# A change to a kernel

A Trainium2 kernel in raw Bass. Each change is traced through the code before it is run; then its result is given, and at the end why.

## The inputs

The reference program's inputs, by name, type and shape:

~~~text
r_bottom_output: float32 [2048, 128]
ids: int32 [2048, 26]
tbl_0: float32 [1000, 128]
tbl_1: float32 [1250, 128]
tbl_2: float32 [1250, 128]
tbl_3: float32 [1250, 128]
tbl_4: float32 [1250, 128]
tbl_5: float32 [1000, 128]
tbl_6: float32 [1250, 128]
tbl_7: float32 [1000, 128]
tbl_8: float32 [1250, 128]
tbl_9: float32 [125000, 128]
tbl_10: float32 [12500, 128]
tbl_11: float32 [1000, 128]
tbl_12: float32 [1250, 128]
tbl_13: float32 [1000, 128]
tbl_14: float32 [1000, 128]
tbl_15: float32 [1000, 128]
tbl_16: float32 [12500, 128]
tbl_17: float32 [1250, 128]
tbl_18: float32 [1000, 128]
tbl_19: float32 [12500, 128]
tbl_20: float32 [1250, 128]
tbl_21: float32 [12500, 128]
tbl_22: float32 [1250, 128]
tbl_23: float32 [1000, 128]
tbl_24: float32 [12500, 128]
tbl_25: float32 [1000, 128]
W_top1: float32 [479, 512]
b_top1: float32 [512]
W_top2: float32 [512, 256]
b_top2: float32 [256]
W_top3: float32 [256, 1]
~~~

## The kernel

This version passes the check below.

~~~python
from contextlib import ExitStack
import numpy as np
import concourse.bass as bass
from concourse import mybir
F32 = mybir.dt.float32
F16 = mybir.dt.float16
BF16 = mybir.dt.bfloat16
I32 = mybir.dt.int32
ALU = mybir.AluOpType
ACT = mybir.ActivationFunctionType
P = 128
BATCH = 2048
D = 128
NTAB = 26
NF = NTAB + 1
FP = 32
TILES = BATCH // P
TB = 2
BLOCKS = TILES // TB
NB = TB * P
S = 4
Q = P // S
QB = TB * Q
UQ = 8
UNITS = Q // UQ
K = (NF - 1) // 2
FC = 9
PC = FC * K
NC = NF // FC
GW = NF + K
H1, H2 = 512, 256
V = 1000
VP = 125
VC = V // VP
SPLIT = 3
ONEHOT = [0, 5, 7, 11, 13]
X = len(ONEHOT)
GATHERED = [f for f in range(NTAB) if f not in ONEHOT]
NG = len(GATHERED)
ORDER = [0] + [f + 1 for f in GATHERED] + [f + 1 for f in ONEHOT]
def cut(total, sizes):
    out, at = [], 0
    for n in sizes:
        out.append(range(at, at + n))
        at += n
    assert at == total
    return out
ROWS = cut(NG + 1, [4] * (NG // 4) + [NG + 1 - 4 * (NG // 4)])
PICKS = [range(NG + 1 + r.start, NG + 1 + r.stop) for r in cut(X, [4, X - 4])]
NR = len(ROWS)
STEPS = [("pick", 0, 0), ("gram", 1), ("rows", 0, 0), ("rows", 0, 1), ("pick", 0, 1), ("rows", 0, 2),
         ("pick", 1, 0)] + [("rows", 0, k) for k in range(3, NR)] \
    + [("pick", 1, 1), ("gram", 0), ("rows", 1, 0), ("rows", 1, 1), ("dense", 0), ("dense", 1), ("rows", 1, 2),
       ("dense", 2), ("dense", 3), ("rows", 1, 3), ("dense", 4), ("dense", 5), ("dense", 6)] \
    + [("rows", 1, k) for k in range(4, NR)]
GROUP_AT = {step: n for n, step in enumerate(s for s in STEPS if s[0] in ("pick", "rows"))}
GROUPS = len(GROUP_AT)
assert GROUPS % 2 == 0
ROWS_END = [GROUP_AT["rows", t, NR - 1] + 1 for t in range(TB)]
PICKS_END = [GROUP_AT["pick", t, 1] + 1 for t in range(TB)]
TILE_START = [min(n for s, n in GROUP_AT.items() if s[1] == t) for t in range(TB)]
TILE_END = [max(n for s, n in GROUP_AT.items() if s[1] == t) + 1 for t in range(TB)]
MLP = 7
def pair_rows():
    rows = []
    for f in range(NF):
        for k in range(1, K + 1):
            a, b = sorted((ORDER[f], ORDER[(f + k) % NF]))
            rows.append(a * NF - a * (a + 1) // 2 + b - a - 1)
    return rows
def wait(eng, sem, value):
    if isinstance(value, int) and value <= 0:
        return
    eng.wait_ge(sem, value)
def tower(nc, bottom, idx_rows, idx_cols, tables, w1p, w1b, b1, w2, b2, w3, consts, out):
    with ExitStack() as ctx:
        def sb(name, shape, dt=F32):
            return ctx.enter_context(nc.sbuf_tensor(name, shape, dt))
        def sem(name):
            return ctx.enter_context(nc.semaphore(name))
        const = sb("const", [P, P + VC])
        ident = const[:, 0:P]
        w1p_sb = sb("w1p_sb", [PC, NC, H1])
        w1b_sb = sb("w1b_sb", [P, H1])
        w2_sb = sb("w2_sb", [P, H1 // P, H2])
        w3_sb = sb("w3_sb", [P, H2 // P])
        b1_sb = sb("b1_sb", [P, H1 // P])
        b2_sb = sb("b2_sb", [P, H2 // P])
        parts = sb("parts", [VP, X, SPLIT, VC, D], BF16)
        raw = [sb(f"raw{n}", [VP, VC, D]) for n in range(2)]
        idx = [sb(f"idx{t}", [P, NG], I32) for t in range(TB)]
        rows = [sb(f"rows{t}", [P, NG + 1, D]) for t in range(TB)]
        ids32 = [sb(f"ids32_{t}", [P, X * P], I32) for t in range(TB)]
        ids16 = [sb(f"ids16_{t}", [P, X * P], F16) for t in range(TB)]
        onehot = [sb(f"onehot{t}", [VP, VC, X * P], BF16) for t in range(TB)]
        feat = [sb(f"feat{t}", [P, Q, S, FP]) for t in range(TB)]
        gram = sb("gram", [P, NF, QB])
        pairs = sb("pairs", [PC, NC, S, QB])
        botT = sb("botT", [P, S, TB, Q])
        h1 = sb("h1", [P, H1 // P, NB])
        h2 = sb("h2", [P, H2 // P, NB])
        y = sb("y", [1, BLOCKS, NB])
        scratch = nc.dram_tensor("scratch", (BLOCKS, P, GW, QB), F32, kind="Internal").ap()
        turn_ps = ctx.enter_context(nc.psum_tensor("turn_ps", [P, 2, 4, P], F32))
        gram_ps = ctx.enter_context(nc.psum_tensor("gram_ps", [P, 2, UQ, P], F32))
        mlp_ps = ctx.enter_context(nc.psum_tensor("mlp_ps", [P, 2, 512], F32))
        const_in = sem("const_in")
        weights_in = sem("weights_in")
        raw_in = [sem(f"raw_in{n}") for n in range(2)]
        part_hi = sem("part_hi")
        rest_hi = sem("rest_hi")
        part_mid = sem("part_mid")
        part_lo = sem("part_lo")
        pad_zero = sem("pad_zero")
        idx_in = [sem(f"idx_in{t}") for t in range(TB)]
        bottom_in = [sem(f"bottom_in{t}") for t in range(TB)]
        ids_in = [sem(f"ids_in{t}") for t in range(TB)]
        gathered = [[sem(f"gathered{t}_{k}") for k in range(len(ROWS))] for t in range(TB)]
        tile_open = sem("tile_open")
        group_done = sem("group_done")
        group_out = sem("group_out")
        ids_fp16 = sem("ids_fp16")
        onehot_done = sem("onehot_done")
        unit_done = sem("unit_done")
        unit_out = sem("unit_out")
        gram_stored = sem("gram_stored")
        pairs_in = [sem(f"pairs_in{c}") for c in range(NC)]
        bot_done = sem("bot_done")
        mlp_done = sem("mlp_done")
        mlp_out = sem("mlp_out")
        y_stored = sem("y_stored")
        block = ctx.enter_context(nc.Block())
        @block.sync
        def _(sp):
            def load_tile(b, t):
                T = TB * b + t
                wait(sp, group_done, GROUPS * (b - 1) + ROWS_END[t])
                sp.dma_start(idx[t][:, :], idx_rows[T]).then_inc(idx_in[t], 16)
                sp.dma_start(rows[t][:, 0, :], bottom[T]).then_inc(bottom_in[t], 16)
                wait(sp, ids_fp16, T - 1)
                sp.dma_start(ids32[t][:, :], idx_cols[T].to_broadcast((P, X * P))).then_inc(ids_in[t], 16)
            def turn_gram(b):
                sp.wait_ge(unit_out, TB * UNITS * (b + 1))
                sp.dma_start(scratch[b, :, 0:NF, :], gram[:, :, :]).then_inc(gram_stored, 16)
                sp.dma_start(scratch[b, :, NF:GW, :], gram[:, 0:K, :]).then_inc(gram_stored, 16)
                sp.wait_ge(gram_stored, 2 * 16 * (b + 1))
                sp.wait_ge(bot_done, b + 1)
                for c in range(NC):
                    for s in range(S):
                        flat = scratch[b, s * FP:(s + 1) * FP, :, :].rearrange("f g q -> (f g) q")
                        at = FC * c * (GW + 1) + 1
                        src = flat[at:at + FC * (GW + 1), :].rearrange("(f g) n -> f g n", g=GW + 1)[:, 0:K, :]
                        sp.dma_start(pairs[:, c, s, :], src).then_inc(pairs_in[c], 16)
            def store_y(first, end):
                sp.wait_ge(mlp_out, MLP * end)
                sp.dma_start(out[:, first:end, :], y[:, first:end, :]).then_inc(y_stored, 16)
            sp.dma_start(const[:, :], consts).then_inc(const_in, 16)
            load_tile(0, 0)
            def load_raw(x):
                wait(sp, part_lo, x - 1)
                sp.dma_start(raw[x % 2][:, :, :], tables[ONEHOT[x]].rearrange("(c p) d -> p c d", p=VP))\
                    .then_inc(raw_in[x % 2], 16)
            load_raw(0)
            load_raw(1)
            load_tile(0, 1)
            for dst, src in ((w1p_sb, w1p), (w1b_sb, w1b), (w2_sb, w2), (w3_sb, w3), (b1_sb, b1), (b2_sb, b2)):
                sp.dma_start(dst[:], src).then_inc(weights_in, 16)
            for x in range(2, X):
                load_raw(x)
            load_tile(1, 0)
            with sp.Fori(1, BLOCKS - 1) as i:
                load_tile(i, 1)
                turn_gram(i - 1)
                load_tile(i + 1, 0)
            load_tile(BLOCKS - 1, 1)
            turn_gram(BLOCKS - 2)
            turn_gram(BLOCKS - 1)
            store_y(0, BLOCKS - 1)
            store_y(BLOCKS - 1, BLOCKS)
            sp.wait_ge(y_stored, 16 * 2)
        @block.gpsimd
        def _(pool):
            def gather_tile(b, t):
                pool.wait_ge(idx_in[t], 16 * (b + 1))
                wait(pool, group_done, GROUPS * (b - 1) + ROWS_END[t])
                pool.sem_inc(tile_open, 1)
                for k, group in enumerate(ROWS):
                    for j in group:
                        if j == 0:
                            continue
                        pool.indirect_dma_start(
                            rows[t][:, j, :], None, tables[GATHERED[j - 1]],
                            bass.IndirectOffsetOnAxis(ap=idx[t][:, j - 1:j], axis=0)).then_inc(gathered[t][k], 16)
            for t in range(TB):
                gather_tile(0, t)
            with pool.Fori(1, BLOCKS) as i:
                for t in range(TB):
                    gather_tile(i, t)
        @block.tensor
        def _(pe):
            def group_slot(b, n):
                wait(pe, group_out, GROUPS * b + n - 1)
            def turn_rows(b, t, k):
                n = GROUP_AT["rows", t, k]
                group_slot(b, n)
                if k == 0:
                    pe.wait_ge(bottom_in[t], 16 * (b + 1))
                loads = len([j for j in ROWS[k] if j])
                pe.wait_ge(gathered[t][k], 16 * loads * (b + 1))
                for a, j in enumerate(ROWS[k]):
                    last = pe.transpose(turn_ps[:, n % 2, a, :], rows[t][:, j, :], ident)
                last.then_inc(group_done, 1)
            def pick_rows(b, t, g):
                n = GROUP_AT["pick", t, g]
                group_slot(b, n)
                pe.wait_ge(onehot_done, TB * b + t + 1)
                for a, j in enumerate(PICKS[g]):
                    x = j - NG - 1
                    if isinstance(b, int) and t == 0:
                        pe.wait_ge(part_lo, x + 1)
                    for c in range(VC):
                        for m in range(SPLIT):
                            last = pe.matmul(turn_ps[:, n % 2, a, :], parts[:, x, m, c, :],
                                             onehot[t][:, c, x * P:(x + 1) * P],
                                             start=(c == 0 and m == 0), stop=(c == VC - 1 and m == SPLIT - 1))
                last.then_inc(group_done, 1)
            def gram_unit(b, t, u):
                T = TB * b + t
                if u == 0:
                    pe.wait_ge(group_out, GROUPS * b + TILE_END[t])
                wait(pe, unit_out, UNITS * T + u - 1)
                for r in range(UQ):
                    q = u * UQ + r
                    last = pe.matmul(gram_ps[:, u % 2, r, 0:S * NF], feat[t][:, q, :, :],
                                     feat[t][:, q, :, 0:NF], start=(r % 4 == 0), stop=True,
                                     skip_group_check=True)
                last.then_inc(unit_done, 1)
            def dense(b, j):
                if j == 0:
                    pe.wait_ge(bot_done, b + 1)
                    if isinstance(b, int) and b == 0:
                        pe.wait_ge(weights_in, 16 * 6)
                if j >= 2:
                    pe.wait_ge(mlp_out, MLP * b + (1, 2, 4, 4, 6)[j - 2])
                if j < 4:
                    cols = slice(j * P, (j + 1) * P)
                    pe.matmul(mlp_ps[:, j % 2, 0:NB], w1b_sb[:, cols],
                              botT[:, :, :, :].rearrange("d s t q -> d (s t q)"), start=True, stop=False)
                    for c in range(NC):
                        if j == 0:
                            pe.wait_ge(pairs_in[c], 16 * S * (b + 1))
                        last = pe.matmul(mlp_ps[:, j % 2, 0:NB], w1p_sb[:, c, cols],
                                         pairs[:, c, :, :].rearrange("p s q -> p (s q)"),
                                         start=False, stop=(c == NC - 1))
                elif j < 6:
                    cols = slice((j - 4) * P, (j - 3) * P)
                    for c in range(4):
                        last = pe.matmul(mlp_ps[:, j % 2, 0:NB], w2_sb[:, c, cols], h1[:, c, :],
                                         start=(c == 0), stop=(c == 3))
                else:
                    for c in range(2):
                        last = pe.matmul(mlp_ps[0:1, 0, 0:NB], w3_sb[:, c:c + 1], h2[:, c, :],
                                         start=(c == 0), stop=(c == 1))
                last.then_inc(mlp_done, 1)
            def block_steps(b):
                for step in STEPS:
                    if step[0] == "pick":
                        pick_rows(b, *step[1:])
                    elif step[0] == "rows":
                        turn_rows(b, *step[1:])
                    elif step[0] == "gram" and step[1] == 0:
                        for u in range(UNITS):
                            gram_unit(b, 0, u)
                    elif isinstance(b, int) and b == 0:
                        continue
                    elif step[0] == "gram":
                        for u in range(UNITS):
                            gram_unit(b - 1, 1, u)
                    else:
                        dense(b - 1, step[1])
            pe.wait_ge(const_in, 16)
            pe.wait_ge(pad_zero, TB)
            block_steps(0)
            with pe.Fori(1, BLOCKS) as i:
                block_steps(i)
            for u in range(UNITS):
                gram_unit(BLOCKS - 1, 1, u)
            for j in range(MLP):
                dense(BLOCKS - 1, j)
        @block.scalar
        def _(act):
            def group_copy(b, kind, t, k):
                n = GROUP_AT[kind, t, k]
                group = ROWS[k] if kind == "rows" else PICKS[k]
                act.wait_ge(group_done, GROUPS * b + n + 1)
                if n == TILE_START[t]:
                    wait(act, unit_done, UNITS * (TB * (b - 1) + t + 1))
                    wait(act, bot_done, b)
                act.activation(feat[t][:, :, :, group.start:group.stop].rearrange("d q s f -> d f s q"),
                               turn_ps[:, n % 2, 0:len(group), :].rearrange("d f (s q) -> d f s q", s=S),
                               ACT.Copy).then_inc(group_out, 1)
            def bottom_copy(b):
                act.wait_ge(group_out, GROUPS * (b + 1))
                for t in range(TB):
                    last = act.activation(botT[:, :, t, :], feat[t][:, :, :, 0].rearrange("d q s -> d s q"), ACT.Copy)
                last.then_inc(bot_done, 1)
            def dense_copy(b, j):
                act.wait_ge(mlp_done, MLP * b + j + 1)
                if j < 4:
                    last = act.activation(h1[:, j, :], mlp_ps[:, j % 2, 0:NB], ACT.Relu, bias=b1_sb[:, j:j + 1])
                elif j < 6:
                    last = act.activation(h2[:, j - 4, :], mlp_ps[:, j % 2, 0:NB], ACT.Relu,
                                          bias=b2_sb[:, j - 4:j - 3])
                else:
                    last = act.activation(y[0:1, b, :].rearrange("p (t s q) -> p s t q", s=S, t=TB),
                                          mlp_ps[0:1, 0, 0:NB].rearrange("p (s t q) -> p s t q", s=S, t=TB), ACT.Copy)
                last.then_inc(mlp_out, 1)
            def block_steps(b):
                for step in STEPS:
                    if step[0] in ("pick", "rows"):
                        group_copy(b, *step)
                    elif step[0] == "dense" and not (isinstance(b, int) and b == 0):
                        dense_copy(b - 1, step[1])
                bottom_copy(b)
            for x in range(X):
                act.wait_ge(raw_in[x % 2], 16 * (x // 2 + 1))
                act.activation(parts[:, x, 0, :, :], raw[x % 2][:, :, :], ACT.Copy).then_inc(part_hi, 1)
                act.wait_ge(rest_hi, x + 1)
                act.activation(parts[:, x, 1, :, :], raw[x % 2][:, :, :], ACT.Copy).then_inc(part_mid, 1)
            act.wait_ge(weights_in, 16 * 6)
            block_steps(0)
            with act.Fori(1, BLOCKS) as i:
                block_steps(i)
            for j in range(MLP):
                dense_copy(BLOCKS - 1, j)
        @block.vector
        def _(dve):
            def onehots(b, t):
                dve.wait_ge(ids_in[t], 16 * (b + 1))
                dve.tensor_copy(ids16[t][:, :], ids32[t][:, :]).then_inc(ids_fp16, 1)
                dve.wait_ge(ids_fp16, TB * b + t + 1)
                wait(dve, group_done, GROUPS * (b - 1) + PICKS_END[t])
                for c in range(VC):
                    last = dve.tensor_scalar(onehot[t][:, c, :], ids16[t][0:VP, :], const[0:VP, P + c:P + c + 1],
                                             None, ALU.is_equal)
                last.then_inc(onehot_done, 1)
            def gram_copy(T, t):
                if t == 0:
                    wait(dve, gram_stored, 16 * T)
                for u in range(UNITS):
                    dve.wait_ge(unit_done, UNITS * T + u + 1)
                    at = t * Q + u * UQ
                    for s in range(S):
                        last = dve.tensor_copy(
                            gram[s * FP:(s + 1) * FP, :, at:at + UQ].rearrange("p g q -> p q g"),
                            gram_ps[s * FP:(s + 1) * FP, u % 2, :, s * NF:(s + 1) * NF])
                    last.then_inc(unit_out, 1)
            for t in range(TB):
                dve.memset(feat[t][:, :, :, NF:FP], 0.0).then_inc(pad_zero, 1)
            dve.wait_ge(const_in, 16)
            for x in range(X):
                dve.wait_ge(part_hi, x + 1)
                dve.tensor_tensor(raw[x % 2][:, :, :], raw[x % 2][:, :, :], parts[:, x, 0, :, :],
                                  ALU.subtract).then_inc(rest_hi, 1)
                dve.wait_ge(part_mid, x + 1)
                dve.wait_ge(rest_hi, x + 1)
                dve.tensor_tensor(parts[:, x, 2, :, :], raw[x % 2][:, :, :], parts[:, x, 1, :, :],
                                  ALU.subtract).then_inc(part_lo, 1)
                if x == 1:
                    onehots(0, 0)
            onehots(0, 1)
            gram_copy(0, 0)
            with dve.Fori(1, BLOCKS) as i:
                onehots(i, 0)
                gram_copy(2 * i - 1, 1)
                onehots(i, 1)
                gram_copy(2 * i, 0)
            gram_copy(TILES - 1, 1)
def kernel(**inputs):
    import concourse.bacc as bacc
    from concourse.bass_utils import run_bass_kernel_spmd
    nc = bacc.Bacc("TRN2", target_bir_lowering=False, num_devices=1)
    arrays = {}
    def given(name, a):
        a = np.ascontiguousarray(a)
        arrays[name] = a
        return nc.dram_tensor(name, a.shape, mybir.dt.from_np(a.dtype), kind="ExternalInput").ap()
    ids = np.asarray(inputs["ids"])
    w1 = np.asarray(inputs["W_top1"])
    npairs = NF * K
    bottom = given("bottom", np.asarray(inputs["r_bottom_output"]).reshape(TILES, P, D))
    idx_rows = given("idx_rows", ids[:, GATHERED].reshape(TILES, P, NG))
    idx_cols = given("idx_cols", ids[:, ONEHOT].reshape(TILES, P, X).transpose(0, 2, 1).reshape(TILES, 1, X * P))
    tables = [given(f"tbl_{f}", inputs[f"tbl_{f}"]) for f in range(NTAB)]
    w1p = given("w1p", w1[pair_rows()].reshape(NC, PC, H1).transpose(1, 0, 2))
    w1b = given("w1b", w1[npairs:])
    b1 = given("b1", np.asarray(inputs["b_top1"]).reshape(H1 // P, P).T)
    w2 = given("w2", np.asarray(inputs["W_top2"]).reshape(H1 // P, P, H2).transpose(1, 0, 2))
    b2 = given("b2", np.asarray(inputs["b_top2"]).reshape(H2 // P, P).T)
    w3 = given("w3", np.asarray(inputs["W_top3"]).reshape(H2 // P, P).T)
    consts = np.zeros((P, P + VC), np.float32)
    consts[:, 0:P] = np.eye(P)
    consts[:, P:] = np.arange(P)[:, None] + VP * np.arange(VC)[None, :]
    consts = given("consts", consts)
    out = nc.dram_tensor("out", (1, BLOCKS, NB), F32, kind="ExternalOutput").ap()
    tower(nc, bottom, idx_rows, idx_cols, tables, w1p, w1b, b1, w2, b2, w3, consts, out)
    r = run_bass_kernel_spmd(nc, [arrays], core_ids=[0])
    return r.results[0]["out"].reshape(BATCH, 1)
~~~

## The check

Each version is built for the chip and then run in the instruction-level simulator with its race detector on. The run must end, and the outputs must be finite and agree with the reference within bounds. A version can fail by a data race, a semaphore race, a deadlock, NaN or inf, wrong values, a read of memory that it has not written, or a refusal by the build. The simulator fills memory that was never written with NaN and refuses most reads of bytes that still belong to an earlier tile. The race detector takes semaphore waits and drains, with what follows from them, as order. Queue order serves between TensorE's matmuls and transposes, except in the row-tile case below; on another engine it does not order a compute instruction's write after an earlier compute instruction's read, whatever the distance. It also counts as data races, when nothing orders them, two engines on one PSUM bank and 32-partition quadrant, reads included; two matmuls from different row tiles of one tiling mode into one bank and quadrant; and two Pool instructions in which different Q7 cores both read or both write the same 16 partitions, the cores being counted from each operand's start partition. A wait on an engine's compute instruction covers its earlier compute instructions. Most reads of SBUF or PSUM bytes last written under another tensor's name are refused, padding included.

## Change 1, to the kernel above

~~~diff
--- before.py
+++ after.py
@@ -48,16 +48,15 @@
 ROWS = cut(NG + 1, [4] * (NG // 4) + [NG + 1 - 4 * (NG // 4)])
 PICKS = [range(NG + 1 + r.start, NG + 1 + r.stop) for r in cut(X, [4, X - 4])]
 NR = len(ROWS)
-STEPS = [("pick", 0, 0), ("gram", 1), ("rows", 0, 0), ("rows", 0, 1), ("pick", 0, 1), ("rows", 0, 2),
+STEPS = [("pick", 0, 1), ("gram", 1), ("pick", 0, 0), ("rows", 0, 0), ("rows", 0, 1), ("rows", 0, 2),
          ("pick", 1, 0)] + [("rows", 0, k) for k in range(3, NR)] \
-    + [("pick", 1, 1), ("gram", 0), ("rows", 1, 0), ("rows", 1, 1), ("dense", 0), ("dense", 1), ("rows", 1, 2),
-       ("dense", 2), ("dense", 3), ("rows", 1, 3), ("dense", 4), ("dense", 5), ("dense", 6)] \
-    + [("rows", 1, k) for k in range(4, NR)]
+    + [("pick", 1, 1), ("gram", 0), ("rows", 1, 0), ("dense", 1), ("rows", 1, 1), ("rows", 1, 2), ("dense", 2),
+       ("rows", 1, 3), ("dense", 3)] + [("rows", 1, k) for k in range(4, NR)]
 GROUP_AT = {step: n for n, step in enumerate(s for s in STEPS if s[0] in ("pick", "rows"))}
 GROUPS = len(GROUP_AT)
 assert GROUPS % 2 == 0
 ROWS_END = [GROUP_AT["rows", t, NR - 1] + 1 for t in range(TB)]
-PICKS_END = [GROUP_AT["pick", t, 1] + 1 for t in range(TB)]
+PICKS_END = [max(GROUP_AT["pick", t, g] for g in range(2)) + 1 for t in range(TB)]
 TILE_START = [min(n for s, n in GROUP_AT.items() if s[1] == t) for t in range(TB)]
 TILE_END = [max(n for s, n in GROUP_AT.items() if s[1] == t) + 1 for t in range(TB)]
 MLP = 7
@@ -103,7 +102,7 @@
         scratch = nc.dram_tensor("scratch", (BLOCKS, P, GW, QB), F32, kind="Internal").ap()
         turn_ps = ctx.enter_context(nc.psum_tensor("turn_ps", [P, 2, 4, P], F32))
         gram_ps = ctx.enter_context(nc.psum_tensor("gram_ps", [P, 2, UQ, P], F32))
-        mlp_ps = ctx.enter_context(nc.psum_tensor("mlp_ps", [P, 2, 512], F32))
+        mlp_ps = ctx.enter_context(nc.psum_tensor("mlp_ps", [P, 2, 2, NB], F32))
         const_in = sem("const_in")
         weights_in = sem("weights_in")
         raw_in = [sem(f"raw_in{n}") for n in range(2)]
@@ -136,9 +135,9 @@
                 T = TB * b + t
                 wait(sp, group_done, GROUPS * (b - 1) + ROWS_END[t])
                 sp.dma_start(idx[t][:, :], idx_rows[T]).then_inc(idx_in[t], 16)
-                sp.dma_start(rows[t][:, 0, :], bottom[T]).then_inc(bottom_in[t], 16)
                 wait(sp, ids_fp16, T - 1)
                 sp.dma_start(ids32[t][:, :], idx_cols[T].to_broadcast((P, X * P))).then_inc(ids_in[t], 16)
+                sp.dma_start(rows[t][:, 0, :], bottom[T]).then_inc(bottom_in[t], 16)
             def turn_gram(b):
                 sp.wait_ge(unit_out, TB * UNITS * (b + 1))
                 sp.dma_start(scratch[b, :, 0:NF, :], gram[:, :, :]).then_inc(gram_stored, 16)
@@ -154,13 +153,13 @@
             def store_y(first, end):
                 sp.wait_ge(mlp_out, MLP * end)
                 sp.dma_start(out[:, first:end, :], y[:, first:end, :]).then_inc(y_stored, 16)
-            sp.dma_start(const[:, :], consts).then_inc(const_in, 16)
-            load_tile(0, 0)
             def load_raw(x):
                 wait(sp, part_lo, x - 1)
                 sp.dma_start(raw[x % 2][:, :, :], tables[ONEHOT[x]].rearrange("(c p) d -> p c d", p=VP))\
                     .then_inc(raw_in[x % 2], 16)
+            load_tile(0, 0)
             load_raw(0)
+            sp.dma_start(const[:, :], consts).then_inc(const_in, 16)
             load_raw(1)
             load_tile(0, 1)
             for dst, src in ((w1p_sb, w1p), (w1b_sb, w1b), (w2_sb, w2), (w3_sb, w3), (b1_sb, b1), (b2_sb, b2)):
@@ -235,33 +234,37 @@
                                      feat[t][:, q, :, 0:NF], start=(r % 4 == 0), stop=True,
                                      skip_group_check=True)
                 last.then_inc(unit_done, 1)
-            def dense(b, j):
-                if j == 0:
+            def dense(b, layer):
+                if layer == 1:
                     pe.wait_ge(bot_done, b + 1)
                     if isinstance(b, int) and b == 0:
                         pe.wait_ge(weights_in, 16 * 6)
-                if j >= 2:
-                    pe.wait_ge(mlp_out, MLP * b + (1, 2, 4, 4, 6)[j - 2])
-                if j < 4:
-                    cols = slice(j * P, (j + 1) * P)
-                    pe.matmul(mlp_ps[:, j % 2, 0:NB], w1b_sb[:, cols],
-                              botT[:, :, :, :].rearrange("d s t q -> d (s t q)"), start=True, stop=False)
+                    for j in range(4):
+                        pe.matmul(mlp_ps[:, j // 2, j % 2, :], w1b_sb[:, j * P:(j + 1) * P],
+                                  botT[:, :, :, :].rearrange("d s t q -> d (s t q)"),
+                                  start=(j % 2 == 0), stop=False, skip_group_check=True)
                     for c in range(NC):
-                        if j == 0:
-                            pe.wait_ge(pairs_in[c], 16 * S * (b + 1))
-                        last = pe.matmul(mlp_ps[:, j % 2, 0:NB], w1p_sb[:, c, cols],
-                                         pairs[:, c, :, :].rearrange("p s q -> p (s q)"),
-                                         start=False, stop=(c == NC - 1))
-                elif j < 6:
-                    cols = slice((j - 4) * P, (j - 3) * P)
-                    for c in range(4):
-                        last = pe.matmul(mlp_ps[:, j % 2, 0:NB], w2_sb[:, c, cols], h1[:, c, :],
-                                         start=(c == 0), stop=(c == 3))
+                        pe.wait_ge(pairs_in[c], 16 * S * (b + 1))
+                        for j in range(4):
+                            last = pe.matmul(mlp_ps[:, j // 2, j % 2, :], w1p_sb[:, c, j * P:(j + 1) * P],
+                                             pairs[:, c, :, :].rearrange("p s q -> p (s q)"),
+                                             start=False, stop=(c == NC - 1), skip_group_check=True)
+                            if c == NC - 1:
+                                last.then_inc(mlp_done, 1)
+                elif layer == 2:
+                    for j in range(2):
+                        for c in range(4):
+                            if j == 0:
+                                pe.wait_ge(mlp_out, MLP * b + max(2, c + 1))
+                            last = pe.matmul(mlp_ps[:, j, 0, :], w2_sb[:, c, j * P:(j + 1) * P], h1[:, c, :],
+                                             start=(c == 0), stop=(c == 3))
+                        last.then_inc(mlp_done, 1)
                 else:
                     for c in range(2):
-                        last = pe.matmul(mlp_ps[0:1, 0, 0:NB], w3_sb[:, c:c + 1], h2[:, c, :],
+                        pe.wait_ge(mlp_out, MLP * b + 5 + c)
+                        last = pe.matmul(mlp_ps[0:1, 0, 0, :], w3_sb[:, c:c + 1], h2[:, c, :],
                                          start=(c == 0), stop=(c == 1))
-                last.then_inc(mlp_done, 1)
+                    last.then_inc(mlp_done, 1)
             def block_steps(b):
                 for step in STEPS:
                     if step[0] == "pick":
@@ -285,8 +288,8 @@
                 block_steps(i)
             for u in range(UNITS):
                 gram_unit(BLOCKS - 1, 1, u)
-            for j in range(MLP):
-                dense(BLOCKS - 1, j)
+            for layer in (1, 2, 3):
+                dense(BLOCKS - 1, layer)
         @block.scalar
         def _(act):
             def group_copy(b, kind, t, k):
@@ -304,17 +307,20 @@
                 for t in range(TB):
                     last = act.activation(botT[:, :, t, :], feat[t][:, :, :, 0].rearrange("d q s -> d s q"), ACT.Copy)
                 last.then_inc(bot_done, 1)
-            def dense_copy(b, j):
-                act.wait_ge(mlp_done, MLP * b + j + 1)
-                if j < 4:
-                    last = act.activation(h1[:, j, :], mlp_ps[:, j % 2, 0:NB], ACT.Relu, bias=b1_sb[:, j:j + 1])
-                elif j < 6:
-                    last = act.activation(h2[:, j - 4, :], mlp_ps[:, j % 2, 0:NB], ACT.Relu,
-                                          bias=b2_sb[:, j - 4:j - 3])
-                else:
-                    last = act.activation(y[0:1, b, :].rearrange("p (t s q) -> p s t q", s=S, t=TB),
-                                          mlp_ps[0:1, 0, 0:NB].rearrange("p (s t q) -> p s t q", s=S, t=TB), ACT.Copy)
-                last.then_inc(mlp_out, 1)
+            def dense_copy(b, layer):
+                for j in {1: range(4), 2: range(4, 6), 3: range(6, 7)}[layer]:
+                    act.wait_ge(mlp_done, MLP * b + (j // 2 * 2 + 2 if layer == 1 else j + 1))
+                    if layer == 1:
+                        last = act.activation(h1[:, j, :], mlp_ps[:, j // 2, j % 2, :], ACT.Relu,
+                                              bias=b1_sb[:, j:j + 1])
+                    elif layer == 2:
+                        last = act.activation(h2[:, j - 4, :], mlp_ps[:, j - 4, 0, :], ACT.Relu,
+                                              bias=b2_sb[:, j - 4:j - 3])
+                    else:
+                        last = act.activation(y[0:1, b, :].rearrange("p (t s q) -> p s t q", s=S, t=TB),
+                                              mlp_ps[0:1, 0, 0, :].rearrange("p (s t q) -> p s t q", s=S, t=TB),
+                                              ACT.Copy)
+                    last.then_inc(mlp_out, 1)
             def block_steps(b):
                 for step in STEPS:
                     if step[0] in ("pick", "rows"):
@@ -331,8 +337,8 @@
             block_steps(0)
             with act.Fori(1, BLOCKS) as i:
                 block_steps(i)
-            for j in range(MLP):
-                dense_copy(BLOCKS - 1, j)
+            for layer in (1, 2, 3):
+                dense_copy(BLOCKS - 1, layer)
         @block.vector
         def _(dve):
             def onehots(b, t):
@@ -358,6 +364,7 @@
             for t in range(TB):
                 dve.memset(feat[t][:, :, :, NF:FP], 0.0).then_inc(pad_zero, 1)
             dve.wait_ge(const_in, 16)
+            onehots(0, 0)
             for x in range(X):
                 dve.wait_ge(part_hi, x + 1)
                 dve.tensor_tensor(raw[x % 2][:, :, :], raw[x % 2][:, :, :], parts[:, x, 0, :, :],
@@ -366,14 +373,12 @@
                 dve.wait_ge(rest_hi, x + 1)
                 dve.tensor_tensor(parts[:, x, 2, :, :], raw[x % 2][:, :, :], parts[:, x, 1, :, :],
                                   ALU.subtract).then_inc(part_lo, 1)
-                if x == 1:
-                    onehots(0, 0)
             onehots(0, 1)
             gram_copy(0, 0)
             with dve.Fori(1, BLOCKS) as i:
                 onehots(i, 0)
+                onehots(i, 1)
                 gram_copy(2 * i - 1, 1)
-                onehots(i, 1)
                 gram_copy(2 * i, 0)
             gram_copy(TILES - 1, 1)
 def kernel(**inputs):
~~~

### Trace

1. The hunks in order.
 - `STEPS` is reordered: ("pick",0,1) comes first, and dense steps are now 1, 2, 3. `PICKS_END` becomes a max.
 - `mlp_ps` goes from [P,2,512] to [P,2,2,NB].
 - `load_tile`: the bottom DMA moves last. SP prologue: `const` goes after `load_raw(0)`.
 - PE `dense(b, layer)`: layer 1 runs four interleaved groups over two banks. `mlp_done` and `mlp_out` waits change.
 - ACT `dense_copy(b, layer)`: follows the same layers.
 - DVE: `onehots(0,0)` moves before the table loop, and `onehots(i,1)` before `gram_copy(2*i-1,1)`.

2. Constants. NG = 21, so ROWS has 22 entries in 6 groups (NR = 6); PICKS are 22..25 and 26. Group numbers: pick01=0, pick00=1, rows00..02=2..4, pick10=5, rows03..05=6..8, pick11=9, rows10..15=10..15. GROUPS = 16, even. ROWS_END = [9,16], PICKS_END = [2,10], TILE_START = [0,5], TILE_END = [9,16]. The max is needed for tile 0, since pick00 is now the later one, and it gives 2.

3. Can block 0 start with pick01? x = 4 makes PE wait `part_lo` ≥ 5. The chain behind it is `load_raw(2..4)`, which waits `part_lo` 1..3, then ACT `part_hi`/`part_mid` and the DVE subtractions. None waits on PE. Before them SP runs `load_tile(0,1)`, whose waits are all ≤ 0 and vanish. DVE runs `onehots(0,0)` first; it needs `const_in` and `ids_in[0]`, both queued by SP with no wait before them. Block 0 starts, and `pick` of tile 1, which has no `part_lo` wait, follows on PE.

4. Does DVE's new order deadlock? `onehots(i,1)` needs `load_tile(i,1)`, which waits `group_done` ≥ 16i and `ids_fp16` ≥ 2i.
 - i=1: PE must finish block 0. Its gram 0 needs `gram_copy(0,0)`, which is before the loop; gram 1 and dense are skipped. Count 16 is reached, `gram_copy(1,1)` follows, and block 1's gram 1 proceeds.
 - i=2: count 32 requires block 1 whole: gram 1 (`gram_copy(1,1)`) and gram 0 (`gram_copy(2,0)`, iteration 1, needing `gram_stored` 32 from `turn_gram(0)`). It also needs dense(0,·), fed by `turn_gram(0)` in SP trip 1, before `load_tile(2,0)`. All precede it.
 - i=7: `load_tile(7,1)` comes after the SP loop and before `turn_gram(6)`. Count 112 needs dense(5), fed by `turn_gram(5)` in SP trip 6. `gram_copy(14,0)` waits 224 = 32·7, given by `turn_gram(6)`.
 No cycle appears.

5. Overwrites by the moved onehots. `onehot[1]` is read by groups 5 and 9; the wait 16(i-1)+10 covers both. `onehot[0]`: groups 0 and 1, wait 16(i-1)+2. Is `ids16[t]` rewritten over unfinished DVE reads of the last block? DVE queue order would not serve, but `ids_in[t]` follows SP's `group_done` wait (9 or 16 into block i-1). PE's picks there waited `onehot_done` of those very reads. `ids32[t]` is guarded by `ids_fp16` ≥ T-1, meaning the copy of T-2.

6. Bottom DMA moved below `wait(sp, ids_fp16, T - 1)`. The guard `group_done ... ROWS_END[t]` still stands above it, and the reader still waits `bottom_in[t]`. The preceding ids wait concerns `onehots` of two tiles before, already reached. `const` readers on PE and DVE keep `const_in`.

7. feat reuse. ACT's tile-0 guard now sits on pick01 (n=0): `unit_done` ≥ 4(2(b-1)+1), gram 0 of b-1. Tile 1's sits on pick10 (n=5), waiting 8b, and PE's gram 1 is issued before pick10 in the same block. `bot_done` ≥ b covers column 0. `turn_ps` slots: n waits `group_out` 16b+n-1, so the group two earlier is copied; at n=0, 16b-1 covers group 14 of the last block.

8. `mlp_ps` layout: 2·2·256·4 = 4 KiB, two banks; with 2 for `turn_ps` and 4 for `gram_ps` there are 8. Layer 1 group j sits in bank j//2, half j%2. j=0 has `start` and clears the whole bank; j=1 has start False. Does j=1 add to stale data? The Trainium skill's PSUM page says `first_mm` clears the written bits of the whole 2 KiB bank on the quadrants written, here all four, and a matmul without it overwrites where the bit is clear. j=0 sets only its own 256 columns, so j=1 overwrites. Bank 1 is likewise. The w1p matmuls then add in every half. No second `start` falls in between.

9. Layer 1 against ACT. `mlp_done` rises four times at c=2. ACT j=0,1 wait 7b+2, j=2,3 wait 7b+4. So ACT enters bank 0 only after both halves' last matmul, while PE may still write bank 1. TensorE matmuls complete in program order, by the same skill's tensor-engine page.

10. Layer 2: j=0 writes bank 0 after `mlp_out` ≥ 7b+2, so both bank-0 reads are done. c=2 waits 3, c=3 waits 4; h1[c] is published at c+1. j=1 writes bank 1 after count 4 has been seen, so reads of halves 2 and 3 are over. ACT j=4 waits 7b+5 and reads bank 0 while PE writes bank 1; j=5 waits 7b+6. Layer 3 writes bank 0 after `mlp_out` 7b+5 (j=4's read done), and c=1 waits 7b+6 for h2[1]. ACT's y copy waits 7b+7. Totals per block are 4+2+1 = MLP on both semaphores.

11. Next block's layer 1 writes both banks behind `bot_done` ≥ b+1. Is the old y read finished? ACT issues dense_copy(b-1,3) in block b before `bottom_copy(b)`, whose increment covers earlier ACT work. For b=7 the wait is 8, after dense_copy(6,3). The same increment guards `pairs` against `turn_gram(b)`; `botT` is rewritten only after ACT waited `mlp_done` of layer 1.

12. h1 and h2 rewriting: ACT's waits on `mlp_done` 7b+2 and 7b+5 follow the prior block's PE reads in queue order. The PE weights wait never fires for a loop value, but ACT's `weights_in` wait precedes any `bot_done`, and PE waits on that.

13. PE/ACT interleaving: both follow rows10, layer 1, rows11, rows12, layer 2, rows13, layer 3. rows12 needs `group_out` 16b+11, which ACT gives before its layer-1 copies; layer 2 needs copies that ACT issues before rows11. Progress holds. Operands: outputs [128,256] and [1,256], rhs 256 columns, all as `NB`; `skip_group_check=True` is on the interleaved matmuls, the argument `gram_unit` already uses.

14. Weighing: no fault follows. The riskiest new access is j=1's and j=3's start-less accumulation in a shared bank, closed by `start=(j % 2 == 0)`; next is bank reuse in layer 2, closed by `max(2, c + 1)`. The forecast is that the check passes.

Verdict before the run: it passes the check (chance of passing: 92 in 100).

### Result

The version passed the check.

## Why change 1 passed

A near version failed with a data race:

~~~text
PsumBankConflict: PSUM bank conflict (core 0): Activation READ(mlp_ps) and the earlier PE WRITE(mlp_ps) both use PSUM bank 6, partitions 0-31, and nothing orders them: the earlier instruction is PE instruction #660 and engine Activation is only synchronized with PE instructions through #659.
Prior Instruction I-1355 :  PE Matmult out=[dt.float32@mlp_ps_set+256:[[1024, 128], [1, 256]]] in=[dt.float32@pairs_set+512:[[768, 117], [1, 256]], dt.float32@w1p_sb_set+1152:[[1536, 117], [1, 128]]] start_tensor_calc=False stop_tensor_calc=True tile_size=(128, 128) tile_position=(0, 0)  update:S[mlp_done]++1
[cut]
~~~

From that version to this one:

~~~diff
--- before.py
+++ after.py
@@ -310,5 +310,5 @@
             def dense_copy(b, layer):
                 for j in {1: range(4), 2: range(4, 6), 3: range(6, 7)}[layer]:
-                    act.wait_ge(mlp_done, MLP * b + j + 1)
+                    act.wait_ge(mlp_done, MLP * b + (j // 2 * 2 + 2 if layer == 1 else j + 1))
                     if layer == 1:
                         last = act.activation(h1[:, j, :], mlp_ps[:, j // 2, j % 2, :], ACT.Relu,
~~~

The tightest place is ACT reading one half of a bank that PE shares between two groups. In layer 1, `mlp_ps[:, j // 2, j % 2, :]` puts j=0 and j=1 in one bank, and the last pass (c=2) issues j=0 and then j=1, each raising `mlp_done`. ACT's wait `j // 2 * 2 + 2 if layer == 1` makes counts 2, 2, 4, 4, so a bank is read only after both of its last matmuls.

The near version waited `MLP * b + j + 1`. Its first wait, 7b+1, is met by j=0's matmul alone. The message shows this: PE #660 writes `mlp_ps_set+256` from `w1p_sb_set+1152` (2·512+128: c=2, j=1), while Activation is synchronized only through #659. The read is likely j=0's; the message does not print it. The columns are disjoint, yet the conflict is on bank 6, partitions 0-31. The near version's 7b+3 for j=2 leaves the same gap in the other bank (not run).

The deciding rule is in the message and the PSUM page alike: two engines on one bank and quadrant need an order, whichever bytes they touch. The page reports `PSUM_COLLISION` on the chip for that. Sharing the bank between accumulation groups is sound because only j=0 and j=2 have `start`.

The trace in hindsight. The forecast was right. Step 9 decided it: counts 7b+2 and 7b+4 let ACT into a bank only after both halves' last matmul, which is exactly what the near version lacked. Step 14 ranks the start-less accumulation as riskiest and does not list that wait, though step 9 had closed it. The pass settles, for the simulator, the doubts on accumulation in a shared bank (step 8), bank reuse in layer 2 (step 10) and the DVE reorder (step 4). It settles nothing about the chip.

When matmul outputs are repacked so that two groups share a PSUM bank and quadrant, recount every reader's wait per bank: it must cover the last TensorE write to any column there that does not itself wait for that read, not only to the columns read.
